# A change to a kernel

A Trainium2 kernel in Tile for eight cores. Each change is traced through the code before it is run; then its result is given, and at the end why.

## The inputs

From the reference program:

~~~python
kernel_name = 'mk_audio_tower_d1_tok_audfeat1024_r4_675259'
~~~

The reference program's inputs, by name, type and shape, before any split over the cores:

~~~text
x: bfloat16 [8, 750, 256]
L0_tok_W: bfloat16 [256, 768]
L0_tok_b: bfloat16 [256]
L0_attn_Wk: bfloat16 [256, 256]
L0_attn_Wq: bfloat16 [256, 256]
L0_attn_Wv: bfloat16 [256, 256]
L0_attn_Wp: bfloat16 [256, 256]
L0_attn_bp: bfloat16 [256]
L0_ffn_w1: bfloat16 [4, 256, 1024]
L0_ffn_b1: bfloat16 [4, 1024]
L0_ffn_w2: bfloat16 [4, 1024, 256]
L0_ffn_b2: bfloat16 [4, 256]
L0_ffn_wr: bfloat16 [256, 4]
L0_ffn_br: bfloat16 [4]
~~~

## The kernel

This version passes the check below.

~~~python
import numpy as np
import ml_dtypes
import concourse.bass as bass
import concourse.tile as tile
from concourse import mybir
from concourse.libnrt import PhysicalAddress, get_dma_mask_from_physical, logical_to_physical_core_id
BF = mybir.dt.bfloat16
F32 = mybir.dt.float32
ACT = mybir.ActivationFunctionType
ALU = mybir.AluOpType
AX = mybir.AxisListType
ENG = mybir.EngineType
T = 744
TS = [128, 128, 128, 128, 128, 104]
Q0 = [0, 384]
QN = [384, 360]
EXP_SET = "natural_log_exp_and_others"
GELU_SET = "gelu_and_others"
def input_shard_spec():
    return {"x": (("core_a", "core_b", "hbm"), None, None)}
def _consts():
    ident = np.eye(128, dtype=np.float32)
    mix = np.zeros((3, 128, 128), np.float32)
    onesp = np.zeros((3, 128, 128), np.float32)
    for k in range(3):
        for a in range(4):
            for b in range(4):
                if a != b:
                    mix[k, 32 * a, 32 * b + k] = 1.0
        for b in range(4):
            onesp[k, 0:4, 32 * b + k] = 1.0
    row0 = np.zeros((128, 128), np.float32)
    row0[0, :] = 1.0
    return np.concatenate([ident, row0, *mix, *onesp], axis=1).astype(ml_dtypes.bfloat16)
def _cf():
    p = np.arange(128)
    even = ((p % 32) < 16).astype(np.float32)
    tri = np.zeros((4, 4), np.float32)
    for e in range(4):
        for j in range(e):
            tri[e, j] = 1.0
    eps = np.full((128, 1), 1e-5, np.float32)
    hm = (p[:, None] // 16 == np.arange(8)[None, :]).astype(np.float32)
    return np.concatenate(
        [even[:, None], 1 - even[:, None], np.tile(tri.reshape(1, 16), (128, 1)), eps, hm], axis=1
    ).astype(np.float32)
def kernel(tc, ins, outs):
    nc = tc.nc
    out = outs[0]
    x = ins["x"]
    V, S, G, PE = nc.vector, nc.scalar, nc.gpsimd, nc.tensor
    cdram = nc.inline_tensor(_consts(), name="kconst_bf")
    cfdram = nc.inline_tensor(_cf(), name="kconst_f")
    with (
        tc.sbuf_pool(name="per", bufs=1) as per,
        tc.sbuf_pool(name="work", bufs=2) as work,
        tc.sbuf_pool(name="slow", bufs=1) as slow,
        tc.sbuf_pool(name="pp", bufs=8) as pp,
        tc.psum_pool(name="psS", bufs=2) as psS,
        tc.psum_pool(name="psO", bufs=1) as psO,
        tc.psum_pool(name="psM", bufs=1) as psM,
        tc.psum_pool(name="psF", bufs=2) as psF,
    ):
        cb = per.tile([128, 8, 128], BF, name="cb")
        cf = per.tile([128, 27], F32, name="cf")
        xs = per.tile([128, 6, 256], BF, name="xs")
        tw = per.tile([128, 2, 768], BF, name="tw")
        aw = per.tile([128, 4, 2, 256], BF, name="aw")
        w1 = [per.tile([128, 2, 1024], BF, name=f"w1_{e}") for e in range(4)]
        w2 = [per.tile([128, 8, 256], BF, name=f"w2_{e}") for e in range(4)]
        b1r = per.tile([32, 128], BF, name="b1r")
        b2r = per.tile([4, 256], BF, name="b2r")
        wr = per.tile([128, 2, 4], BF, name="wr")
        bb = per.tile([128, 2, 256], BF, name="bb")
        brb = per.tile([128, 4], BF, name="brb")
        xT = [per.tile([128, 2, 512], BF, name="xTa"), per.tile([128, 2, 384], BF, name="xTb")]
        twT = per.tile([128, 6, 256], BF, name="twT")
        awT = [per.tile([128, 2, 256], BF, name=f"awT{i}") for i in range(4)]
        h = [per.tile([128, 256], F32, name=f"h{i}") for i in range(6)]
        h2 = [per.tile([128, 256], F32, name=f"hr{i}") for i in range(6)]
        lgs = [per.tile([128, 3, 4], F32, name=f"lgs{i}") for i in range(2)]
        sels = [per.tile([128, 3, 4], F32, name=f"sels{i}") for i in range(2)]
        anchor = [per.tile([128, 1], F32, name=f"anc{i}") for i in range(2)]
        hn = [per.tile([128, 3, 256], BF, name=f"hn{i}") for i in range(2)]
        hnT = [per.tile([128, 2, 384], BF, name=f"hnT{i}") for i in range(2)]
        qT = [per.tile([128, 2, 384], BF, name=f"qT{i}") for i in range(2)]
        kM = [per.tile([128, 2, 8, 384], BF, name=f"kM{i}") for i in range(2)]
        v1 = [per.tile([128, 3, 16, 17], BF, name=f"v1_{i}") for i in range(2)]
        b1c = per.tile([128, 32], F32, name="b1c")
        gpad = per.tile([128, 32], BF, name="gpad")
        cg = per.tile([128, 256], BF, name="cg")
        dmat = per.tile([128, 3, 256], BF, name="dmat")
        y = [per.tile([128, 3, 256], BF, name=f"y{i}") for i in range(2)]
        yT = [per.tile([128, 2, 384], BF, name=f"yT{i}") for i in range(2)]
        xnT = [per.tile([128, 2, 384], BF, name=f"xnT{i}") for i in range(2)]
        gt = [per.tile([128, 3, 4], F32, name=f"gt{i}") for i in range(2)]
        gp = [per.tile([128, 4, 32], BF, name=f"gp{i}") for i in range(2)]
        ot = [per.tile([128, 3, 256], BF, name=f"ot{i}") for i in range(2)]
        hT = [[per.tile([128, 8, 384], BF, name=f"hT{e}")] for e in range(4)]
        rcs = [per.tile([128, 2, 3, 8, 1], F32, name=f"rc{i}") for i in range(2)]
        flag = [per.tile([1, 1], mybir.dt.int32, name=f"flag{i}") for i in range(2)]
        every = per.tile([128, 7, 6, 256], BF, name="every")
        warm = per.tile([128, 512], BF, name="warm")
        V.memset(warm[:], 0.0)
        nc.sync.dma_start(xs[:, 0:2, :], x[0, 0:256, :].rearrange("(t p) d -> p t d", p=128))
        nc.scalar.dma_start(cb[:, 0:2, :], cdram[:, 0:256].rearrange("p (k c) -> p k c", c=128))
        nc.sync.dma_start(xs[:, 2:4, :], x[0, 256:512, :].rearrange("(t p) d -> p t d", p=128))
        nc.scalar.dma_start(tw[:], ins["L0_tok_W"][:, :].rearrange("(c p) d -> p c d", p=128))
        for i, n in ((0, "Wq"), (1, "Wk"), (2, "Wv"), (3, "Wp")):
            nc.sync.dma_start(aw[:, i, :, :], ins["L0_attn_" + n][:, :].rearrange("(c p) d -> p c d", p=128))
        V.memset(bb[:], 0.0)
        G.dma_start(cf[:], cfdram[:, :])
        nc.sync.dma_start(bb[0:1, 0, :], ins["L0_tok_b"][:].unsqueeze(0))
        nc.sync.dma_start(xs[:, 4, :], x[0, 512:640, :])
        nc.sync.dma_start(xs[0:110, 5, :], x[0, 640:750, :])
        nc.sync.dma_start(bb[0:1, 1, :], ins["L0_attn_bp"][:].unsqueeze(0))
        nc.sync.dma_start(b1r[:], ins["L0_ffn_b1"][:, :].rearrange("e (m p) -> (e m) p", p=128))
        nc.sync.dma_start(wr[:], ins["L0_ffn_wr"][:, :].rearrange("(c p) e -> p c e", p=128))
        nc.sync.dma_start(brb[:], ins["L0_ffn_br"][:].unsqueeze(0).broadcast_to([128, 4]))
        for e in range(4):
            nc.sync.dma_start(w1[e][:], ins["L0_ffn_w1"][e, :, :].rearrange("(c p) h -> p c h", p=128))
        nc.sync.dma_start(b2r[:], ins["L0_ffn_b2"][:, :])
        nc.sync.dma_start(cb[:, 2:8, :], cdram[:, 256:1024].rearrange("p (k c) -> p k c", c=128))
        for e in range(4):
            nc.sync.dma_start(w2[e][:], ins["L0_ffn_w2"][e, :, :].rearrange("(m p) d -> p m d", p=128))
        ident = cb[:, 0, :]
        row0 = cb[:, 1, :]
        onesc = per.tile([128, 1], BF, name="onesc")
        V.memset(onesc[:], 1.0)
        V.memset(v1[0][:, :, :, 16:17], 1.0)
        V.memset(v1[1][:, :, :, 16:17], 1.0)
        G.memset(cg[:], 0.0)
        G.memset(gp[0][:], 0.0)
        G.memset(gp[1][:], 0.0)
        G.memset(ot[1][:, 2, :], 0.0)
        V.memset(rcs[0][:], 1.0)
        V.memset(rcs[1][:], 1.0)
        man = tc.manual_schedule(engines={ENG.Activation})
        man.__enter__()
        S.preload_act_table_set(EXP_SET)
        def big(dt=F32, n=512):
            return psS.tile([128, 2, n], dt, name="S", tag="S")
        def misc(shape, dt=F32):
            return psM.tile(shape, dt, name="m", tag="m")
        def fbank(shape, dt=F32):
            return psF.tile(shape, dt, name="f", tag="f")
        def obank(shape, dt=F32):
            return psO.tile(shape, dt, name="po", tag="po")
        def xpose_x(g):
            tl = range(0, 4) if g == 0 else range(4, 6)
            if g == 0:
                for c in range(2):
                    p = fbank([128, 512], BF)
                    for k, i in enumerate(tl):
                        PE.transpose(p[:, k * 128:k * 128 + 128], xs[:, i, c * 128:(c + 1) * 128], ident)
                    (V.tensor_copy if c == 0 else S.copy)(xT[0][:, c, :], p[:])
                V.tensor_copy(xT[1][:, :, 0:128], xT[0][:, :, 384:512])
                return
            p = misc([128, 2, 256], BF)
            for c in range(2):
                for k, i in enumerate(tl):
                    n = 128 if i < 5 else 110
                    PE.transpose(p[:, c, k * 128:k * 128 + n], xs[0:n, i, c * 128:(c + 1) * 128], ident[0:n, 0:n])
            V.tensor_copy(xT[1][:, :, 128:366], p[:, :, 0:238])
        def xpose_tw():
            for o in range(2):
                p = misc([128, 768], BF) if o == 0 else obank([128, 768], BF)
                for k in range(6):
                    PE.transpose(p[:, k * 128:(k + 1) * 128], tw[:, o, k * 128:(k + 1) * 128], ident)
                pv = p[:].rearrange("p (k o) -> p k o", k=6)
                if o == 0:
                    V.tensor_copy(twT[:, :, 0:128], pv)
                else:
                    S.copy(twT[:, 0:3, 128:256], pv[:, 0:3, :])
                    S.copy(twT[:, 3:6, 128:256], pv[:, 3:6, :])
        def xpose_aw(w, dve):
            p = big(BF, 1024)
            for m in range(2):
                for o in range(2):
                    for c in range(2):
                        PE.transpose(p[:, m, (c * 2 + o) * 128:(c * 2 + o + 1) * 128], aw[:, w + m, o, c * 128:(c + 1) * 128], ident)
            for m in range(2):
                (V.tensor_copy if dve else S.copy)(awT[w + m][:].rearrange("p c q -> p (c q)"), p[:, m, 0:512])
        lnw = {}
        late = []
        def conv_tile(hf, k):
            if k == 0:
                lnw[hf] = (work.tile([128, 3, 6], F32, name="st"), work.tile([128, 3, 2], F32, name="mv"))
                if hf == 1:
                    V.memset(lnw[hf][1][:], 1.0)
            st, mv = lnw[hf]
            n = TS[3 * hf + k]
            hk = h[3 * hf + k]
            if k == 2 - hf or (hf, k) == (1, 0):
                p = big()[:, 0, 0:256]
            else:
                p = fbank([128, 256])
            pk = p[0:n, :]
            PE.matmul(pk, row0[:, 0:n], bb[:, 0, :], start=True, stop=False)
            for j in range(3):
                for c in range(2):
                    t0 = k * 128 + 3 * j
                    PE.matmul(pk, xT[hf][:, c, t0:t0 + n], twT[:, j * 2 + c, :], start=False, stop=(j == 2 and c == 1))
            V.bn_stats(st[0:n, k, :], pk)
            V.bn_aggr(mv[0:n, k, :], st[0:n, k, :])
            if hf == 0 and k == 2:
                ln1_rs(0)
            if hf == 1 and k == 0:
                late.append(lambda: S.copy(hk[0:n, :], pk))
            else:
                S.copy(hk[0:n, :], pk)
        def ln1_rs(hf):
            mv = lnw[hf][1]
            rs = work.tile([128, 3], F32, name="rs")
            S.activation(rs[:], mv[:, :, 1], ACT.Ln, bias=cf[:, 18:19])
            S.activation(rs[:], rs[:], ACT.Exp, scale=-0.5)
            lnw[hf] = lnw[hf] + (rs,)
        def ln1(hf):
            if hf == 1:
                ln1_rs(hf)
            st, mv, rs = lnw[hf]
            for k in range(3):
                n = TS[3 * hf + k]
                V.tensor_scalar(hn[hf][0:n, k, :], h[3 * hf + k][0:n, :], mv[0:n, k, 0:1], rs[0:n, k:k + 1], op0=ALU.subtract, op1=ALU.mult)
        def xpose(dst, src, hf, psum):
            for c in range(2):
                for k in range(3):
                    n = TS[3 * hf + k]
                    PE.transpose(psum[:, c, k * 128:k * 128 + n], src[0:n, k, c * 128:(c + 1) * 128], ident[0:n, 0:n])
            V.tensor_copy(dst[:, :, 0:QN[hf]], psum[:, :, 0:QN[hf]])
        def qk(hf, hg):
            n = QN[hf]
            for w in (1, 0):
                p = fbank([128, 384])
                for c in range(2):
                    PE.matmul(p[:, 0:n], awT[w][:, c, hg * 128:(hg + 1) * 128], hnT[hf][:, c, 0:n], start=(c == 0), stop=(c == 1))
                if w == 0:
                    if hf == 0 and hg == 0:
                        S.copy(qT[hf][:, hg, 0:n], p[:, 0:n])
                    else:
                        V.tensor_copy(qT[hf][:, hg, 0:n], p[:, 0:n])
                else:
                    kk = work.tile([128, 384], BF, name="kk")
                    V.tensor_copy(kk[:, 0:n], p[:, 0:n])
                    for hl in range(8):
                        V.tensor_scalar(kM[hf][:, hg, hl, 0:n], kk[:, 0:n], cf[:, 19 + hl:20 + hl], None, op0=ALU.mult)
        def vproj(hf):
            for k in range(3):
                n = TS[3 * hf + k]
                p = fbank([128, 256])
                for c in range(2):
                    PE.matmul(p[0:n, :], hnT[hf][:, c, k * 128:k * 128 + n], awT[2][:, c, :], start=(c == 0), stop=(c == 1))
                V.tensor_copy(v1[hf][0:n, k, :, 0:16], p[0:n, :].rearrange("p (h d) -> p h d", h=16))
        UNITS = [
            [[(0, 0, 384)], [(1, 128, 256), (2, 256, 128)]],
            [[(0, 0, 360)], [(1, 0, 360)], [(2, 0, 360)], [(3, 0, 360)], [(4, 128, 232), (5, 256, 104)]],
        ]
        po_t = {}
        def unit_qk(hf, hg, pr, u):
            st = big()
            for a in range(2):
                off = 0
                for (kt, qo, n) in UNITS[hf][u]:
                    kn = TS[kt]
                    PE.matmul(
                        st[0:kn, a, off:off + n],
                        kM[kt // 3][:, hg, 2 * pr + a, (kt % 3) * 128:(kt % 3) * 128 + kn],
                        qT[hf][:, hg, qo:qo + n],
                        start=True, stop=True, skip_group_check=True,
                    )
                    off += n
            return st
        def unit_exp(hf, u, st, P):
            off = 0
            for (kt, qo, n) in UNITS[hf][u]:
                kn = TS[kt]
                S.activation(P[0:kn, :, off:off + n], st[0:kn, :, off:off + n], ACT.Exp, scale=0.25)
                if kt >= 3 * hf:
                    G.affine_select(
                        P[0:kn, :, off:off + kn], P[0:kn, :, off:off + kn],
                        pattern=[[0, 2], [1, kn]], compare_op=ALU.is_ge, fill=0.0, base=0, channel_multiplier=-1,
                    )
                off += n
        def av(hf, hg, pr, u, P):
            if (hf, hg) not in po_t:
                po_t[hf, hg] = psO.tile([128, 3, 136], F32, name="po", tag="po")
                PE.matmul(po_t[hf, hg][:].rearrange("p a b -> p (a b)"), warm[:, 0:128], warm[:, 0:408], start=True, stop=False, skip_group_check=True)
            po = po_t[hf, hg]
            for a in range(2):
                hl = 2 * pr + a
                off = 0
                for (kt, qo, nn) in UNITS[hf][u]:
                    kn = TS[kt]
                    for qt in range(qo // 128, 3):
                        g = hf * 3 + qt
                        n = TS[g]
                        c0 = off + qt * 128 - qo
                        PE.matmul(
                            po[0:n, qt, hl * 17:hl * 17 + 17],
                            P[0:kn, a, c0:c0 + n],
                            v1[kt // 3][0:kn, kt % 3, hg * 8 + hl, :],
                            start=False, stop=(kt == g), skip_group_check=True,
                        )
                    off += nn
        def norm(hf, hg):
            po = po_t[hf, hg]
            pv = po[:].rearrange("p t (h d) -> p t h d", d=17)
            rc = rcs[hf][:, hg]
            for (a, b, n) in ([(0, 3, 128)] if hf == 0 else [(0, 2, 128), (2, 3, 104)]):
                V.reciprocal(rc[0:n, a:b], pv[0:n, a:b, :, 16:17])
                V.tensor_tensor(
                    y[hf][0:n, a:b, hg * 128:(hg + 1) * 128].rearrange("p t (h d) -> p t h d", d=16),
                    pv[0:n, a:b, :, 0:16], rc[0:n, a:b].broadcast_to([n, b - a, 8, 16]), op=ALU.mult)
        def check(hf):
            r = rcs[hf][:].rearrange("p a b c d -> p (a b c d)")
            mm = work.tile([128, 2], F32, name="mm")
            ok = work.tile([128, 2], F32, name="ok")
            bad = work.tile([128, 1], BF, name="bad")
            V.tensor_reduce(mm[:, 0:1], r, axis=AX.X, op=ALU.max)
            V.tensor_reduce(mm[:, 1:2], r, axis=AX.X, op=ALU.min)
            V.tensor_scalar(ok[:, 0:1], mm[:, 0:1], 1e20, None, op0=ALU.is_le)
            V.tensor_scalar(ok[:, 1:2], mm[:, 1:2], 1e-30, ok[:, 0:1], op0=ALU.is_ge, op1=ALU.mult)
            V.tensor_scalar(bad[:], ok[:, 1:2], -1.0, 1.0, op0=ALU.mult, op1=ALU.add)
            pf = misc([1, 1])
            PE.matmul(pf[:], bad[:], onesc[:], start=True, stop=True)
            V.tensor_copy(flag[hf][:], pf[:])
        def safe_attention(hf):
            wk = [min(384, T - 384 * b) for b in range(hf + 1)]
            with tc.For_i(0, 8, 1) as hl:
                for hg in range(2):
                    for qt in range(3):
                        g = 3 * hf + qt
                        n = TS[g]
                        st = big()
                        for b in range(hf + 1):
                            w = min(wk[b], 128 * (g + 1) - 384 * b)
                            PE.matmul(st[0:n, b, 0:w], qT[hf][:, hg, qt * 128:qt * 128 + n],
                                      kM[b][:, hg, bass.ds(hl, 1), 0:w].rearrange("p h t -> p (h t)"), start=True, stop=True)
                        nk = min(T, 128 * (g + 1))
                        sc = slow.tile([128, 768], F32, name="sc")
                        for b in range(hf + 1):
                            w = min(wk[b], nk - 384 * b)
                            V.tensor_copy(sc[0:n, 384 * b:384 * b + w], st[0:n, b, 0:w])
                        G.affine_select(sc[0:n, 128 * g:128 * g + n], sc[0:n, 128 * g:128 * g + n], pattern=[[-1, n]],
                                        compare_op=ALU.is_ge, fill=-3e38, base=0, channel_multiplier=1)
                        mx = work.tile([128, 1], F32, name="mx")
                        V.tensor_reduce(mx[0:n], sc[0:n, 0:nk], axis=AX.X, op=ALU.max)
                        V.tensor_scalar(sc[0:n, 0:nk], sc[0:n, 0:nk], mx[0:n], None, op0=ALU.subtract)
                        pq = slow.tile([128, 768], BF, name="pq")
                        S.activation(pq[0:n, 0:nk], sc[0:n, 0:nk], ACT.Exp, scale=0.25)
                        pt = psS.tile([128, 8, 128], BF, name="S", tag="S")
                        for kt in range(g + 1):
                            kn = TS[kt]
                            PE.transpose(pt[0:kn, kt, 0:n], pq[0:n, 128 * kt:128 * kt + kn], ident[0:n, 0:n])
                        ptb = slow.tile([128, 6, 128], BF, name="ptb")
                        if g == 5:
                            V.tensor_copy(ptb[:, 0:5, 0:n], pt[:, 0:5, 0:n])
                            V.tensor_copy(ptb[0:104, 5, 0:n], pt[0:104, 5, 0:n])
                        else:
                            V.tensor_copy(ptb[:, 0:g + 1, 0:n], pt[:, 0:g + 1, 0:n])
                        po = misc([128, 17])
                        for kt in range(g + 1):
                            kn = TS[kt]
                            PE.matmul(po[0:n, :], ptb[0:kn, kt, 0:n], v1[kt // 3][0:kn, kt % 3, bass.ds(hl + 8 * hg, 1), :].rearrange("p h d -> p (h d)"), start=(kt == 0), stop=(kt == g))
                        rq = work.tile([128, 1], F32, name="rq")
                        V.reciprocal(rq[0:n], po[0:n, 16:17])
                        V.tensor_scalar(y[hf][0:n, qt, bass.ds(hl * 16 + 128 * hg, 16)], po[0:n, 0:16], rq[0:n], None, op0=ALU.mult)
        def guard(hf):
            nonlocal man
            man.__exit__(None, None, None)
            rv = nc.values_load(flag[hf][:], min_val=0, max_val=128)
            with tc.If(rv != 0, preferred_fallthrough_block=False):
                safe_attention(hf)
                for c in range(2):
                    y_xpose(hf, c)
                mv, rs = proj(hf)
                xn = ln2(hf, mv, rs)
                xn_xpose(hf, xn)
            man = tc.manual_schedule(engines={ENG.Activation})
            man.__enter__()
            S.copy(anchor[hf][:], xnT[hf][:, 0, 0:1])
        def y_xpose(hf, c):
            pt = misc([128, 384], BF)
            for k in range(3):
                n = TS[3 * hf + k]
                PE.transpose(pt[:, k * 128:k * 128 + n], y[hf][0:n, k, c * 128:(c + 1) * 128], ident[0:n, 0:n])
            V.tensor_copy(yT[hf][:, c, 0:QN[hf]], pt[:, 0:QN[hf]])
        def proj(hf):
            st = work.tile([128, 3, 6], F32, name="st")
            mv = work.tile([128, 3, 2], F32, name="mv")
            rs = work.tile([128, 3], F32, name="rs")
            if hf == 1:
                V.memset(mv[:], 1.0)
            pb = psO.tile([128, 2, 256], F32, name="po", tag="po") if hf == 1 else None
            for k in range(3):
                i = 3 * hf + k
                n = TS[i]
                p = pb[0:n, k, :] if hf == 1 and k < 2 else fbank([128, 256])[0:n, :]
                PE.matmul(p, row0[:, 0:n], bb[:, 1, :], start=True, stop=False, skip_group_check=True)
                for c in range(2):
                    PE.matmul(p, yT[hf][:, c, k * 128:k * 128 + n], awT[3][:, c, :], start=False, stop=(c == 1), skip_group_check=True)
                V.tensor_tensor(h2[i][0:n, :], p, h[i][0:n, :], op=ALU.add)
                V.bn_stats(st[0:n, k, :], h2[i][0:n, :])
                V.bn_aggr(mv[0:n, k, :], st[0:n, k, :])
            return mv, rs
        def ln2(hf, mv, rs):
            S.activation(rs[:], mv[:, :, 1], ACT.Ln, bias=cf[:, 18:19])
            S.activation(rs[:], rs[:], ACT.Exp, scale=-0.5)
            xn = work.tile([128, 3, 256], BF, name="xn")
            for k in range(3):
                i = 3 * hf + k
                n = TS[i]
                V.tensor_scalar(xn[0:n, k, :], h2[i][0:n, :], mv[0:n, k, 0:1], rs[0:n, k:k + 1], op0=ALU.subtract, op1=ALU.mult)
            return xn
        def xn_xpose(hf, xn):
            pt = misc([128, 2, 384], BF)
            xpose(xnT[hf], xn, hf, pt)
        def router(hf):
            lg, sel = lgs[hf], sels[hf]
            if hf == 1:
                V.memset(lg[:], 0.0)
            pl = misc([128, 3, 4])
            for k in range(3):
                n = TS[3 * hf + k]
                for c in range(2):
                    PE.matmul(pl[0:n, k, :], xnT[hf][:, c, k * 128:k * 128 + n], wr[:, c, :], start=(c == 0), stop=(c == 1))
            for (a, b, n) in ([(0, 3, 128)] if hf == 0 else [(0, 2, 128), (2, 3, 104)]):
                V.tensor_tensor(lg[0:n, a:b, :], pl[0:n, a:b, :], brb[0:n].unsqueeze(1).broadcast_to([n, b - a, 4]), op=ALU.add)
            cmp = work.tile([128, 3, 4, 4], F32, name="cmp")
            eq = work.tile([128, 3, 4, 4], F32, name="eq")
            sm = work.tile([128, 3, 1], F32, name="sm")
            sl_ = work.tile([128, 3, 4], F32, name="sl_")
            lj = lg[:].unsqueeze(2).broadcast_to([128, 3, 4, 4])
            le = lg[:].unsqueeze(3).broadcast_to([128, 3, 4, 4])
            tri = cf[:, 2:18].rearrange("p (a b) -> p a b", a=4).unsqueeze(1).broadcast_to([128, 3, 4, 4])
            V.tensor_tensor(cmp[:], lj, le, op=ALU.is_gt)
            V.tensor_tensor(eq[:], lj, le, op=ALU.is_equal)
            V.tensor_tensor(eq[:], eq[:], tri, op=ALU.mult)
            V.tensor_tensor(cmp[:], cmp[:], eq[:], op=ALU.add)
            V.tensor_reduce(sel[:], cmp[:], axis=AX.X, op=ALU.add)
            V.tensor_scalar(sel[:], sel[:], 1.5, None, op0=ALU.is_lt)
            V.tensor_tensor(sl_[:], sel[:], lg[:], op=ALU.mult)
            V.tensor_reduce(sm[:], sl_[:], axis=AX.X, op=ALU.add)
            V.scalar_tensor_tensor(lg[:], lg[:], 2.0, sm[:].broadcast_to([128, 3, 4]), op0=ALU.mult, op1=ALU.subtract)
        def gates(hf):
            sel = sels[hf]
            th = work.tile([128, 3, 4], F32, name="th")
            S.activation(th[:], lgs[hf][:], ACT.Tanh, scale=0.5)
            V.tensor_scalar(th[:], th[:], 0.5, 0.5, op0=ALU.mult, op1=ALU.add)
            V.tensor_tensor(gt[hf][:], th[:], sel[:], op=ALU.mult)
            V.tensor_copy(gp[hf][:, :, 0:3], gt[hf][:].rearrange("p t e -> p e t"))
        def base(hf):
            p = misc([128, 128], BF)
            PE.transpose(p[:], gp[hf][:].rearrange("p a b -> p (a b)"), ident)
            gT = work.tile([128, 128], BF, name="gT")
            V.tensor_copy(gT[:], p[:])
            for k in range(3):
                n = TS[3 * hf + k]
                p2 = misc([128, 256])
                PE.matmul(p2[:], gT[:], dmat[:, k, :], start=True, stop=True)
                V.tensor_tensor(h2[3 * hf + k][0:n, :], p2[0:n, :], h2[3 * hf + k][0:n, :], op=ALU.add)
        def expert_consts():
            pc = misc([128, 256])
            PE.matmul(pc[:], warm[:, 0:128], warm[:, 0:256], start=True, stop=False, skip_group_check=True)
            for m in range(8):
                for e in range(4):
                    PE.matmul(pc[32 * e:32 * e + 1, :], gpad[:, e * 8 + m:e * 8 + m + 1], w2[e][:, m, :], start=False, stop=(m == 7), tile_position=(0, 32 * e), skip_group_check=True)
            for e in range(4):
                V.tensor_copy(cg[32 * e:32 * e + 1, :], pc[32 * e:32 * e + 1, :])
            for k in range(3):
                pd = misc([128, 256])
                PE.matmul(pd[:], cb[:, 2 + k, :], cg[:], start=True, stop=False)
                PE.matmul(pd[:], cb[0:4, 5 + k, :], b2r[:], start=False, stop=True)
                V.tensor_copy(dmat[:, k, :], pd[:])
        def b1prep():
            pb = misc([128, 32], BF)
            PE.transpose(pb[:], b1r[:], ident[0:32, 0:32])
            V.tensor_copy(b1c[:], pb[:])
        def ffn1(hf, e, mp):
            qn = QN[hf]
            p = big()
            for a in range(2):
                m = 2 * mp + a
                for c in range(2):
                    PE.matmul(p[:, a, 0:qn], w1[e][:, c, m * 128:(m + 1) * 128], xnT[hf][:, c, 0:qn], start=(c == 0), stop=(c == 1))
            for a in range(2):
                m = 2 * mp + a
                S.activation(hT[e][0][:, m, 0:qn], p[:, a, 0:qn], ACT.Gelu, bias=b1c[:, e * 8 + m:e * 8 + m + 1])
        def ffn2(hf, e, k, alt=False):
            i = 3 * hf + k
            n = TS[i]
            p = fbank([128, 256])
            for m in range(8):
                PE.matmul(p[0:n, :], hT[e][0][:, m, k * 128:k * 128 + n], w2[e][:, m, :], start=(m == 0), stop=(m == 7))
            o = h2[i][0:n, :] if e < 3 else ot[hf][0:n, k, :]
            V.scalar_tensor_tensor(o, p[0:n, :], gt[hf][0:n, k, e:e + 1], h2[i][0:n, :], op0=ALU.mult, op1=ALU.add)
        pw = fbank([128, 512])
        for _ in range(7):
            PE.matmul(pw[:], warm[:, 0:128], warm[:], start=True, stop=True)
        xpose_x(0)
        xpose_tw()
        xpose_aw(0, True)
        conv_tile(0, 0)
        xpose_x(1)
        conv_tile(0, 1)
        conv_tile(0, 2)
        ln1(0)
        xpose_aw(2, False)
        conv_tile(1, 0)
        for c in range(2):
            p = misc([128, 384], BF) if c == 0 else obank([128, 384], BF)
            for k in range(3):
                PE.transpose(p[:, k * 128:k * 128 + 128], hn[0][:, k, c * 128:(c + 1) * 128], ident)
            (V.tensor_copy if c == 0 else S.copy)(hnT[0][:, c, :], p[:])
        for f in late:
            f()
        qk(0, 0)
        fillers = []
        def fill(n=1):
            for _ in range(n):
                if fillers:
                    fillers.pop(0)()
        pend = []
        def flush(n=99):
            for _ in range(n):
                if pend:
                    pend.pop(0)()
        def attn_block(hf, hg, d, nfill):
            for _ in attn_units(hf, hg, d, nfill):
                pass
        def attn_units(hf, hg, d, nfill):
            prs = (2 * d, 2 * d + 1)
            nu = len(UNITS[hf])
            for u in range(nu):
                Ps = [pp.tile([128, 2, 384], BF, name="P", tag="P") for _ in prs]
                sts = [unit_qk(hf, hg, pr, u) for pr in prs]
                for st, P in zip(sts, Ps):
                    unit_exp(hf, u, st, P)
                flush()
                fill(nfill)
                for pr, P in zip(prs, Ps):
                    pend.append(lambda pr=pr, P=P, u=u: av(hf, hg, pr, u, P))
                if d == 1 and u == nu - 1:
                    pend.append(lambda: norm(hf, hg))
                yield u
        fillers += [lambda: (vproj(0), conv_tile(1, 1)), lambda: conv_tile(1, 2), lambda: qk(0, 1), lambda: None, lambda: (ln1(1), xpose(hnT[1], hn[1], 1, misc([128, 2, 384], BF))),
                    lambda: qk(1, 0), lambda: vproj(1)]
        for hg in range(2):
            for d in range(2):
                attn_block(0, hg, d, 1)
        pend += [lambda: y_xpose(0, 1), lambda: check(0)]
        fill(99)
        y_xpose(0, 0)
        st = {}
        def f_proj(hf):
            st["mv"] = proj(hf)
        def f_ln2(hf):
            st["xn"] = ln2(hf, *st["mv"])
            xn_xpose(hf, st["xn"])
        fillers += [lambda: qk(1, 1), lambda: b1prep(), lambda: f_proj(0), lambda: None, lambda: None, lambda: f_ln2(0)]
        attn_block(1, 0, 0, 1)
        rest = attn_units(1, 0, 1, 1)
        for _ in range(3):
            next(rest)
        guard(0)
        S.preload_act_table_set(GELU_SET)
        S.activation(gpad[:], b1c[:], ACT.Gelu)
        for mp in range(4):
            ffn1(0, 0, mp)
        router(0)
        gates(0)
        for e in range(1, 3):
            for mp in range(4):
                ffn1(0, e, mp)
            if e == 1:
                expert_consts()
                base(0)
        S.preload_act_table_set(EXP_SET)
        for _ in rest:
            pass
        fillers += [lambda e=e, k=k: ffn2(0, e, k) for e in range(3) for k in range(3)]
        attn_block(1, 1, 0, 1)
        y_xpose(1, 0)
        attn_block(1, 1, 1, 1)
        flush()
        y_xpose(1, 1)
        check(1)
        f_proj(1)
        S.preload_act_table_set(GELU_SET)
        for mp in range(4):
            ffn1(0, 3, mp)
        fill(99)
        S.preload_act_table_set(EXP_SET)
        f_ln2(1)
        for k in range(3):
            ffn2(0, 3, k)
        guard(1)
        S.preload_act_table_set(GELU_SET)
        for mp in range(4):
            ffn1(1, 0, mp)
        router(1)
        gates(1)
        base(1)
        for e in range(1, 4):
            for mp in range(4):
                ffn1(1, e, mp)
                if e < 3 and mp < 3:
                    ffn2(1, e - 1, mp)
                if e == 3 and mp in (1, 3):
                    ffn2(1, 2, mp // 2)
        ffn2(1, 3, 0)
        ffn2(1, 3, 1)
        ffn2(1, 2, 2)
        ffn2(1, 3, 2)
        man.__exit__(None, None, None)
        parts = [(0, 0, 3), (1, 0, 1), (1, 1, 2), (1, 2, 3)]
        def root_of(arm):
            base = arm.logical - arm.logical % 8
            return logical_to_physical_core_id(base, arm.node_id_4, trn_type="TRN2")
        with tc.collective(replica_groups=[list(range(8))], shared_outs=[every[:]], sems=len(parts)) as cc:
            for arm in tc.SwitchCoreId([ENG.Pool, ENG.SP, ENG.Activation], n=512):
                rank = arm.logical % 8
                dst = root_of(arm)
                if rank != 0:
                    pa = PhysicalAddress.from_phys(dst, node_id=arm.node_id_4)
                    mask = get_dma_mask_from_physical(arm.pa.phys, dst)
                    for i, (hf, a, b) in enumerate(parts):
                        cc.remote_dma(
                            every[:, rank - 1, 3 * hf + a:3 * hf + b, :].rearrange("p t d -> p (t d)"),
                            ot[hf][:, a:b, :].rearrange("p t d -> p (t d)"),
                            remote_sem=cc.sems[i], pid=pa.pnc, routing_id=pa.rid, dma_engine_mask=mask)
                else:
                    cc.wait_entry_barrier(synchronizes=[every[:]])
                    total = sum(
                        get_dma_mask_from_physical(
                            logical_to_physical_core_id(arm.logical + r, arm.node_id_4, trn_type="TRN2"), dst).bit_count()
                        for r in range(1, 8))
                    for i, (hf, a, b) in enumerate(parts):
                        for t in range(a, b):
                            g = 3 * hf + t
                            n = TS[g]
                            nc.scalar.dma_start(out[0, g * 128:g * 128 + n, :], ot[hf][0:n, t, :])
                        cc.wait_inc(cc.sems[i], total, acquire=[every[:, :, 3 * hf + a:3 * hf + b, :]])
                        for t in range(a, b):
                            g = 3 * hf + t
                            n = TS[g]
                            nc.sync.dma_start(out[1:8, g * 128:g * 128 + n, :].rearrange("r p d -> p r d"), every[0:n, :, g, :])
~~~

## The check

Each version is built for the chip and then run in the instruction-level simulator with its race detector on. The run must end, and the outputs must be finite and agree with the reference within bounds. A version can fail by a data race, a semaphore race, a deadlock, NaN or inf, wrong values, a read of memory that it has not written, or a refusal by the build. The simulator fills memory that was never written with NaN and refuses most reads of bytes that still belong to an earlier tile. Tile gives a tile its slot at its first write; tiles of one tag take their slots in the order in which the code first writes them, while other ready work may be reordered; a deadlock over slots is found when the kernel is built.

## Change 1, to the kernel above

~~~diff
--- before.py
+++ after.py
@@ -191,7 +191,7 @@
             st, mv = lnw[hf]
             n = TS[3 * hf + k]
             hk = h[3 * hf + k]
-            if k == 2 - hf or (hf, k) == (1, 0):
+            if (hf, k) in ((0, 2), (1, 0)):
                 p = big()[:, 0, 0:256]
             else:
                 p = fbank([128, 256])
@@ -525,43 +525,40 @@
             for _ in range(n):
                 if pend:
                     pend.pop(0)()
-        def attn_block(hf, hg, d, nfill):
-            for _ in attn_units(hf, hg, d, nfill):
-                pass
-        def attn_units(hf, hg, d, nfill):
-            prs = (2 * d, 2 * d + 1)
-            nu = len(UNITS[hf])
-            for u in range(nu):
+        def block(hf, hg, d):
+            return [(hf, hg, d, u) for u in range(len(UNITS[hf]))]
+        def attn(seq):
+            def scores(v):
+                hf, hg, d, u = v
+                return [unit_qk(hf, hg, pr, u) for pr in (2 * d, 2 * d + 1)]
+            sts = scores(seq[0])
+            for i, (hf, hg, d, u) in enumerate(seq):
+                prs = (2 * d, 2 * d + 1)
                 Ps = [pp.tile([128, 2, 384], BF, name="P", tag="P") for _ in prs]
-                sts = [unit_qk(hf, hg, pr, u) for pr in prs]
                 for st, P in zip(sts, Ps):
                     unit_exp(hf, u, st, P)
+                if i + 1 < len(seq):
+                    sts = scores(seq[i + 1])
                 flush()
-                fill(nfill)
+                fill(1)
                 for pr, P in zip(prs, Ps):
-                    pend.append(lambda pr=pr, P=P, u=u: av(hf, hg, pr, u, P))
-                if d == 1 and u == nu - 1:
-                    pend.append(lambda: norm(hf, hg))
-                yield u
+                    pend.append(lambda hf=hf, hg=hg, pr=pr, P=P, u=u: av(hf, hg, pr, u, P))
+                if d == 1 and u == len(UNITS[hf]) - 1:
+                    pend.append(lambda hf=hf, hg=hg: norm(hf, hg))
+                    pend.append(lambda hf=hf, hg=hg: y_xpose(hf, hg))
+                    if hg == 1:
+                        pend.append(lambda hf=hf: check(hf))
         fillers += [lambda: (vproj(0), conv_tile(1, 1)), lambda: conv_tile(1, 2), lambda: qk(0, 1), lambda: None, lambda: (ln1(1), xpose(hnT[1], hn[1], 1, misc([128, 2, 384], BF))),
                     lambda: qk(1, 0), lambda: vproj(1)]
-        for hg in range(2):
-            for d in range(2):
-                attn_block(0, hg, d, 1)
-        pend += [lambda: y_xpose(0, 1), lambda: check(0)]
-        fill(99)
-        y_xpose(0, 0)
         st = {}
         def f_proj(hf):
             st["mv"] = proj(hf)
         def f_ln2(hf):
             st["xn"] = ln2(hf, *st["mv"])
             xn_xpose(hf, st["xn"])
-        fillers += [lambda: qk(1, 1), lambda: b1prep(), lambda: f_proj(0), lambda: None, lambda: None, lambda: f_ln2(0)]
-        attn_block(1, 0, 0, 1)
-        rest = attn_units(1, 0, 1, 1)
-        for _ in range(3):
-            next(rest)
+        fillers += [lambda: None, lambda: qk(1, 1), lambda: b1prep(), lambda: f_proj(0), lambda: None, lambda: None, lambda: f_ln2(0)]
+        d1 = block(1, 0, 1)
+        attn(block(0, 0, 0) + block(0, 0, 1) + block(0, 1, 0) + block(0, 1, 1) + block(1, 0, 0) + d1[:3])
         guard(0)
         S.preload_act_table_set(GELU_SET)
         S.activation(gpad[:], b1c[:], ACT.Gelu)
@@ -576,15 +573,10 @@
                 expert_consts()
                 base(0)
         S.preload_act_table_set(EXP_SET)
-        for _ in rest:
-            pass
+        fillers += [lambda: None] * 2
         fillers += [lambda e=e, k=k: ffn2(0, e, k) for e in range(3) for k in range(3)]
-        attn_block(1, 1, 0, 1)
-        y_xpose(1, 0)
-        attn_block(1, 1, 1, 1)
+        attn(d1[3:] + block(1, 1, 0) + block(1, 1, 1))
         flush()
-        y_xpose(1, 1)
-        check(1)
         f_proj(1)
         S.preload_act_table_set(GELU_SET)
         for mp in range(4):
~~~

### Trace

1. Hunks in order.
 - `conv_tile`: the `big()` condition becomes `(hf, k) in ((0, 2), (1, 0))`. It touches tag S (psS, 2 slots of two banks) and tag f (psF, 2 slots of one bank).
 - `attn_block`/`attn_units` become `block`/`attn`. The scores of unit i+1 are emitted after the exps of unit i, ahead of `flush()` and `fill(1)`. `norm`, `y_xpose` and `check` are queued in `pend`. Tags S, P, po, m.
 - The eager loop, `fill(99)`, `y_xpose(0, 0)` and the `pend +=` line go. A leading `lambda: None` is added to the second filler list. One call `attn(... + d1[:3])` runs before `guard(0)`.
 - After `guard(0)`: two empty fillers, then nine `ffn2`, then `attn(d1[3:] + ...)`. `y_xpose(1, 0)`, `y_xpose(1, 1)` and `check(1)` move into `pend`.

2. Conv condition. The old `k == 2 - hf` gave (0,2) and (1,1), plus (1,0). Only (1,1) moves, to `fbank([128, 256])`, which is 1 KiB per partition in one 2 KiB bank. Its writers and readers are unchanged: matmuls into `pk`, `V.bn_stats`, `S.copy(hk[0:n, :], pk)`. PSUM stays at psS 4 + psO 1 + psM 1 + psF 2 = 8 banks.

3. Would (1,1) have mattered on tag S? It runs inside `fill(1)` at i=0, when the scores of unit 1 already own both S slots. Its `S.copy` precedes exp 1 on the manually ordered Activation engine, so on S it would have closed a cycle. On f the nearest earlier holders are the `qk(0,0)` and three `vproj(0)` tiles. One `qk(0,0)` tile is drained by `S.copy`, before exp 0, and the rest by VectorE. No cycle.

4. Tag S through the first trips. The writes before attention are `xpose_aw(0)`, conv (0,2), `xpose_aw(2)`, conv (1,0). The last is drained by `late`, which runs before `qk(0, 0)`. Then `scores(seq[0])` takes two slots, exps 0 free them, `scores(seq[1])` takes two, exps 1 free them. Does any filler or pended call write S while the next scores hold it? `vproj`, `qk`, `conv_tile(1,1)`, `conv_tile(1,2)`, `proj(0)` and `ffn2` use f. `xpose` here, `y_xpose`, `check`, `b1prep` and `xn_xpose` use m. `av` uses po. None uses S. On the last trip `i + 1 < len(seq)` is false, so no score tile is live when `guard(0)`, `ffn1` or `f_proj(1)` starts.

5. Activation order. Between exps i and exps i+1 come the fillers' Activation instructions. At i=0 and 1 these are the conv `S.copy`s; at i=4 the Ln/Exp of `ln1(1)`; at i=13 the Ln/Exp of `ln2(0)`. Do any need exps i+1? The conv copies need xT and twT. `ln1_rs(1)` needs `mv` from conv (1,0) to (1,2), the last at i=1. `ln2(0)` needs `proj(0)`, thus yT[0], whose units ended at exps 7. All are earlier on Activation, so none waits on a later exp.

6. Hoisted scores against their producers. The sequence is i=0,1 (0,0,0); 2,3 (0,0,1); 4,5 (0,1,0); 6,7 (0,1,1); 8 to 12 (1,0,0) with five units; 13 to 15 three units of (1,0,1). Fillers by trip: 0 `vproj(0)` and conv (1,1); 1 conv (1,2); 2 `qk(0,1)`; 3 None; 4 `ln1(1)` and xpose; 5 `qk(1,0)`; 6 `vproj(1)`; 7 None; 8 `qk(1,1)`; 9 `b1prep`; 10 `f_proj(0)`; 11, 12 None; 13 `f_ln2(0)`.
 - Scores of unit 4 read qT[0] and kM[0] at hg=1 and are emitted in trip 3. `qk(0,1)` was emitted in trip 2, one trip earlier.
 - Scores of unit 8 read qT[1] at hg=0, emitted in trip 7; `qk(1,0)` ran in trip 5.
 - hg=1 of half 1 is first read in the second call; `qk(1,1)` ran in trip 8.
 The added `None` lands in trip 7, where the old code also had an empty fill.

7. `av` against `vproj`. The avs of unit 0 are appended after fill 0 and flushed in trip 1, after `vproj(0)`. v1[1] is first read by unit (1,0,0,3), i=11, flushed at 12; `vproj(1)` was in trip 6. P holds two tiles per unit with one unit of lag, well within 8 slots.

8. The single psO slot. po(0,0) is first written in the flush of trip 1, and `norm(0,0)` flushes in trip 4. The avs of unit 4, the first users of po(0,1), flush in trip 5. `norm(0,1)` flushes in trip 8; po(1,0) starts in trip 9. In the second call, units j=0,1 finish (1,0), its norm flushes at j=2, and po(1,1) starts at j=3. The final `flush()` runs `norm(1,1)` before `proj(1)` writes its po tile. No overlap. Since po(1,0) spans `guard(0)`, does the guarded code want psO? `safe_attention` takes `misc` for its po and `proj(0)` takes fbank: no.

9. y and the check. `norm` writes columns `hg*128:(hg+1)*128`; `y_xpose(hf, hg)` reads columns `c*128`, the same range, immediately after it in `pend`. For hf=1 both stop at 104 rows in the last tile. `check(hf)` is queued only at hg=1, after both `rcs[hf][:, hg]` writes, and rows 104 to 127 hold the memset 1.0. `proj(0)` in trip 10 follows both y_xposes (trips 4 and 8). `f_proj(1)` follows the final flush.

10. Closures and names. The pended lambdas bind hf, hg, pr, P and u as defaults, so the changing loop variables do no harm. `st` inside `attn` is local; the dictionary `st` used by `f_proj` is a separate binding. No caller of the removed functions remains.

11. The second call. It has twelve trips. Trip 0 flushes the two avs left from i=15, in order before the new ones. The eleven fillers run at j=0 to 10, `ffn2(0,0,0)` first at j=2, after `gates(0)`, `base(0)` and `ffn1` for e=0..2. `fill(99)` then finds nothing. `ffn2(0, 3, k)` still follows all of them, so the h2 accumulation order holds.

12. Rows and flags within a score tile. Each `a` owns its own bank; pieces start at disjoint columns with `start=True`. The Trainium skill's PSUM page states that such a start clears bits and not data, so the second piece leaves the first intact, and no piece accumulates. Exp reads exactly the written columns.

13. Weighing. The riskiest new access is the early `scores(seq[4])` in trip 3, closed by `qk(0,1)` standing in trip 2; next is S slot pressure in fillers, closed by conv (1,1) moving to `fbank`. No fault is left on the printed lines; the forecast is a pass.

Verdict before the run: it passes the check (chance of passing: 90 in 100).

### Result

The version passed the check.

## Why change 1 passed

A near version deadlocked:

~~~text
concourse.bass_interp.DeadlockException: Deadlock detected!
Tile po_610 (needed by I-611, InstMatmult from kernel.py::287) is waiting for a slot of tag 'po' (without tag= or offset=, a tile's tag is its name) of pool 'psO' (bufs=1); all of that tag's slots are held by po_447.
Tile S_420 (needed by I-421, InstMatmult from kernel.py::199) is waiting for a slot of tag 'S' (without tag= or offset=, a tile's tag is its name) of pool 'psS' (bufs=2); all of that tag's slots are held by S_398, S_403.
If the tiles on a line above must be live at the same time, raise bufs= for their tag or give some of them another tag.
[cut]
~~~

From that version to this one:

~~~diff
--- before.py
+++ after.py
@@ -192,5 +192,5 @@
             n = TS[3 * hf + k]
             hk = h[3 * hf + k]
-            if k == 2 - hf or (hf, k) == (1, 0):
+            if (hf, k) in ((0, 2), (1, 0)):
                 p = big()[:, 0, 0:256]
             else:
~~~

The riskiest spot is `if i + 1 < len(seq):` / `sts = scores(seq[i + 1])`, which now runs before `fill(1)`. From trip 0 on, the next unit's two score tiles own both psS slots while fillers run. At i=0 the filler is `(vproj(0), conv_tile(1, 1))`. Here `(hf, k) in ((0, 2), (1, 0))` sends conv (1,1) to `fbank([128, 256])`, so no filler writes tag S.

The near version differs only in that line: `k == 2 - hf` is true for (1,1), so it calls `big()`. Its message fits: S_420 is needed at `kernel.py::199`, which by the hunk's line numbers is the conv's first matmul into `pk`, and it waits for a slot held by S_398 and S_403, by the code's order the two score tiles of unit 1. Those are freed only by the exps of unit 1. `manual_schedule(engines={ENG.Activation})` places these after the conv's `S.copy(hk[0:n, :], pk)`, which needs S_420 written: a cycle. The po line (po_610 behind po_447) is likely downstream, po(0,1) waiting for the `norm` of po(0,0).

Before change 1 the same condition was safe, because `unit_qk` and `unit_exp` of a unit both preceded `fill(nfill)`, so the exps that free the score tiles ahead of it came before its `S.copy` on Activation. The rule is from the code and the message: a slot needed by an earlier Activation instruction must not be held for a later one.

On a chip. No chip run of this version is shown, and a pass in the simulator leaves that open.

The trace in hindsight. The forecast was right. Step 3 decided it: it predicted that (1,1) on S "would have closed a cycle", and the near version's message bears this out. Step 4's list of fillers by tag settles the rest of the S slots. The recount agrees: first-call units i=0 to 15, fourteen fillers in trips 0 to 13, twelve trips and eleven fillers in the second call, po(0,1) first written in trip 5 after `norm(0,0)` in trip 4. Step 13 ranks `scores(seq[4])` above the S slots, though the near version broke on the latter. The pass settles the doubts of steps 6 to 9 for the simulator. No step rested on left-out lines.

To carry over. When score tiles are issued one unit ahead of interleaved filler work and own all slots of their PSUM tag, check that no filler writes a tile of the same PSUM tag if its drain on a manually ordered engine precedes the instructions that free the scores.
